# A change to a kernel

A Trainium2 kernel in Tile for eight cores. Each change is traced through the code before it is run; then its result is given, and at the end why.

## The inputs

From the reference program:

~~~python
kernel_name = 'mk_adj_ffn_d1_adj_r2_b1c21b'
~~~

The reference program's inputs, by name, type and shape, before any split over the cores:

~~~text
x: bfloat16 [2048, 512]
adj: bfloat16 [2048, 2048]
L0_gnn_W_seq: bfloat16 [512, 512]
L0_gnn_a1: bfloat16 [32]
L0_gnn_a2: bfloat16 [32]
L0_gnn_W_out: bfloat16 [512, 512]
L0_gnn_b_out: bfloat16 [512]
L0_ffn_ln_g: bfloat16 [512]
L0_ffn_ln_b: bfloat16 [512]
L0_ffn_attn_w: bfloat16 [512, 512]
L0_ffn_attn_b: bfloat16 [512]
L0_ffn_gate_w: bfloat16 [512, 8]
L0_ffn_w1: bfloat16 [8, 512, 2048]
L0_ffn_b1: bfloat16 [8, 2048]
L0_ffn_w2: bfloat16 [8, 2048, 512]
L0_ffn_b2: bfloat16 [8, 512]
L0_ffn_next_w: bfloat16 [512, 512]
L0_ffn_next_b: bfloat16 [512]
~~~

## The kernel

This version passes the check below.

~~~python
from concourse import bass, mybir
import concourse.tile as tile
BF = mybir.dt.bfloat16
F32 = mybir.dt.float32
AF = mybir.ActivationFunctionType
ALU = mybir.AluOpType
AX = mybir.AxisListType
GROUPS = [list(range(8))]
def input_shard_spec():
    e8 = ("core_a", "core_b", "hbm")
    return {
        "L0_ffn_w1": (e8, None, None),
        "L0_ffn_b1": (e8, None),
        "L0_ffn_w2": (e8, None, None),
        "L0_ffn_b2": (e8, None),
    }
def kernel(tc, ins, outs):
    nc = tc.nc
    V, S, P, T, G = nc.vector, nc.scalar, nc.gpsimd, nc.tensor, nc.sync
    ins = {k: v[:] for k, v in ins.items()}
    out = outs[0][:]
    pid = nc.partition_id()
    with (
        tc.tile_pool(name="cst", bufs=1) as cst,
        tc.tile_pool(name="wk", bufs=1) as wk,
        tc.tile_pool(name="ew", bufs=3) as ew,
        tc.tile_pool(name="fb", bufs=1) as fb,
        tc.tile_pool(name="ps", bufs=1, space=bass.MemoryType.PSUM) as ps,
    ):
        def pst(shape, dt, name, tag):
            return ps.tile(shape, dt, name=name, tag=tag, bufs={"u": 2, "f": 1, "yp": 1, "acc0": 1, "acc1": 1}[tag])
        NPOOL = 3
        NA = 8
        NP = 16 * 33 + 16 + 2
        CL = 12.0
        xo = cst.tile([128, 2, 512], BF, name="xo")
        wseq = cst.tile([128, 4, 512], BF, name="wseq")
        kst = cst.tile([128, 4, 2048], BF, name="kst")
        arow = cst.tile([1, 2, 32], BF, name="arow")
        wout = cst.tile([128, 4, 512], BF, name="wout")
        attw = cst.tile([128, 4, 512], BF, name="attw")
        nxtw = cst.tile([128, 4, 512], BF, name="nxtw")
        w1 = cst.tile([128, 4, 2048], BF, name="w1")
        w2 = cst.tile([128, 16, 512], BF, name="w2")
        lng = cst.tile([128, 4], BF, name="lng")
        lnb = cst.tile([128, 4], BF, name="lnb")
        brow = cst.tile([128, 512], BF, name="brow")
        brows = cst.tile([24, 128], BF, name="brows")
        hpb = cst.tile([128, 2, 512], BF, name="hpb")
        okv = cst.tile([128, 1], F32, name="okv")
        bcol = cst.tile([128, 24], F32, name="bcol")
        BN, B1, BA, B2 = 0, 0, 16, 20
        G.dma_start(out=xo[:], in_=ins["x"].rearrange("(b n) d -> n b d", b=2)[bass.ds(pid * 128, 128)])
        for n, nm in enumerate(("L0_gnn_a1", "L0_gnn_a2")):
            S.dma_start(out=arow[:, n, :], in_=ins[nm].unsqueeze(0))
        S.dma_start(out=wseq[:], in_=ins["L0_gnn_W_seq"].rearrange("(k p) m -> p k m", p=128))
        for b in range(2):
            G.dma_start(out=w1[0:64, 2 * b:2 * b + 2, :],
                        in_=ins["adj"][bass.ds(pid * 128 + b * 1024, 128), :].rearrange("(e p) d -> p e d", p=64))
        ident = cst.tile([128, 128], BF, name="ident")
        for dst, src in ((wout[:], ins["L0_gnn_W_out"].rearrange("(k p) m -> p k m", p=128)),
                         (attw[:], ins["L0_ffn_attn_w"].rearrange("(k p) m -> p k m", p=128)),
                         (lng[:], ins["L0_ffn_ln_g"].rearrange("(k p) -> p k", p=128)),
                         (lnb[:], ins["L0_ffn_ln_b"].rearrange("(k p) -> p k", p=128))):
            G.dma_start(out=dst, in_=src)
        wz = cst.tile([128, 512], BF, name="wz")
        ones = cst.tile([128, 128], BF, name="ones")
        mhalf = cst.tile([128, 2], F32, name="mhalf")
        flg = cst.tile([128, 4], F32, name="flg")
        flb = cst.tile([128, 1], BF, name="flb")
        flr = cst.tile([1, 1], F32, name="flr")
        fli = cst.tile([1, 1], mybir.dt.int32, name="fli")
        junk = cst.tile([128, 4], F32, name="junk")
        epsm = cst.tile([128, 1], F32, name="epsm")
        a16 = cst.tile([128, 4, 2, 16], BF, name="a16")
        sblk = cst.tile([128, 4], F32, name="sblk")
        identf = cst.tile([128, 16], F32, name="identf")
        mvt = cst.tile([128, 4, NA, 64], BF, name="mvt")
        arep = cst.tile([1, 2, 4, 32], BF, name="arep")
        acol = cst.tile([128, 2], F32, name="acol")
        st = wk.tile([128, 2, 6], F32, name="st")
        mv = wk.tile([128, 2, 2], F32, name="mv")
        rs = wk.tile([128, 2], F32, name="rs")
        xn = wk.tile([128, 2, 512], BF, name="xn")
        xnT = wk.tile([128, 4, 256], BF, name="xnT")
        wT = wk.tile([128, 4, 4, 128], BF, name="wT")
        wa = wk.tile([128, 4, 2, 16], BF, name="wa")
        pay = [cst.tile([128, NP], BF, name=f"pay{b}") for b in range(2)]
        ev = [cst.tile([128, 8, NP], BF, name=f"ev{b}") for b in range(2)]
        ev2 = cst.tile([NA, 2048], BF, name="ev2")
        mT = cst.tile([128, 2, 16, 128], BF, name="mT")
        rbc = cst.tile([128, 2, 16 - NA, 128], BF, name="rbc")
        payv = [pay[b][:, 0:528].rearrange("p (h d) -> p h d", h=16) for b in range(2)]
        tpm = {}
        def adj_t(ib, tag):
            tpm[ib] = pst([128, 16, 64], BF, "tpm", tag)
            for t in range(16):
                T.transpose(tpm[ib][:, t, :], w1[0:64, ib, t * 128:(t + 1) * 128], ident[0:64, 0:64])
        def mask_t(eng, ib):
            dst = mT[:, ib // 2, :, (ib % 2) * 64:(ib % 2) * 64 + 64]
            if eng is V:
                V.tensor_scalar(out=dst, in0=tpm[ib][:], scalar1=1e-30, scalar2=None, op0=ALU.max)
            else:
                S.activation(dst, tpm[ib][:], AF.Identity, bias=epsm[:])
        def neg_adj(eng, ib):
            eng.tensor_scalar(out=kst[0:64, ib, :], in0=w1[0:64, ib, :], scalar1=1.0, scalar2=-1e30, op0=ALU.is_lt,
                              op1=ALU.mult)
        def dest(eng, ib):
            eng.tensor_copy(out=kst[64:64 + NA, ib, :].rearrange("p (b r i) -> p r b i", b=2, r=8),
                            in_=ev2[:].rearrange("p (r b i) -> p r b i", r=8, b=2))
        rps = {}
        def rows(hh):
            rps[hh] = pst([128, 4, 256], F32, "rp", "u")
            for h in range(4):
                hd = NA + 4 * hh + h
                T.matmul(rps[hh][:, h, :], lhsT=ident[0:16, hd:hd + 1].to_broadcast([16, 128]), rhs=r1[:],
                         start=(h % 2 == 0), stop=True, skip_group_check=True)
        def rows_copy(hh, b):
            S.copy(out=rbc[:, b, 4 * hh:4 * hh + 4, :], in_=rps[hh][:, :, b * 128:(b + 1) * 128])
        ET = mybir.EngineType
        with tc.manual_schedule(engines={ET.PE, ET.DVE, ET.Activation, ET.Pool}):
            P.memset(ident[:], 0.0)
            P.affine_select(out=ident[:], in_=ident[:], compare_op=ALU.not_equal, fill=1.0, base=0,
                            pattern=[[-1, 128]], channel_multiplier=1)
            V.memset(wz[:], 0.0)
            V.memset(ones[:], 1.0)
            V.memset(mhalf[:], -0.5)
            V.memset(okv[:], 1.0)
            V.memset(epsm[:], 1e-30)
            V.memset(a16[:], 0.0)
            V.memset(brow[:], 0.0)
            V.memset(mvt[64:128], 0.0)
            for b in range(2):
                V.memset(pay[b][:, 545:546], 0.0)
            P.memset(kst[64:128, 0], 0.0)
            P.memset(kst[64:128, 1], 0.0)
            warm = pst([128, 512], F32, "warm", "yp")
            for _ in range(6):
                T.matmul(warm[:], lhsT=wz[:, 0:128], rhs=wz[:], start=True, stop=True)
            V.tensor_reduce(out=sblk[:], in_=ident[:].rearrange("p (q d) -> p q d", q=4), op=ALU.add, axis=AX.X)
            V.tensor_copy(out=identf[:], in_=ident[:, 0:16])
            V.tensor_copy(out=arep[:], in_=arow[:].unsqueeze(2).to_broadcast([1, 2, 4, 32]))
            acp = pst([128, 2], F32, "acp", "f")
            for n in range(2):
                T.matmul(acp[:, n:n + 1], lhsT=arep[:, n].rearrange("p q d -> p (q d)"), rhs=ones[0:1, 0:1],
                         start=(n == 0), stop=True, skip_group_check=True)
            V.tensor_copy(out=acol[:], in_=acp[:])
            for g in range(4):
                V.tensor_tensor(out=a16[:, g, :, 4 * g:4 * g + 4], in0=sblk[:].unsqueeze(1).to_broadcast([128, 2, 4]),
                                in1=acol[:].unsqueeze(2).to_broadcast([128, 2, 4]), op=ALU.mult)
            for _ in range(3):
                T.matmul(warm[:], lhsT=wz[:, 0:128], rhs=wz[:], start=True, stop=True)
            V.tensor_copy(out=mvt[0:64].rearrange("p a h i -> p (a h) i"),
                          in_=ident[0:64, 0:64].unsqueeze(1).to_broadcast([64, 4 * NA, 64]))
            for k2 in range(2):
                wp = pst([128, 2, 4, 128], BF, "wp", f"acc{k2}")
                for kk in range(2):
                    for g in range(4):
                        T.transpose(wp[:, kk, g, :], wseq[:, 2 * k2 + kk, g * 128:(g + 1) * 128], ident[:])
                S.copy(out=wT[:, 2 * k2:2 * k2 + 2], in_=wp[:])
            for _ in range(8):
                T.matmul(warm[:], lhsT=wz[:, 0:128], rhs=wz[:], start=True, stop=True)
            for b in range(2):
                V.bn_stats(out=st[:, b, :], in_=xo[:, b, :])
                V.bn_aggr(out=mv[:, b, :], in_=st[:, b, :])
                V.tensor_scalar(out=rs[:, b:b + 1], in0=mv[:, b, 1:2], scalar1=1e-5, scalar2=None, op0=ALU.add)
                P.tensor_tensor(out=rs[:, b:b + 1], in0=rs[:, b:b + 1], in1=mhalf[:, 0:1], op=ALU.pow)
            tps = []
            for b in range(2):
                V.tensor_scalar(out=xn[:, b, :], in0=xo[:, b, :], scalar1=mv[:, b, 0:1], scalar2=rs[:, b:b + 1],
                                op0=ALU.subtract, op1=ALU.mult)
                P.memset(kst[64:128, 2 + b], 0.0)
                tps.append(pst([128, 4, 128], BF, "tp", "u"))
            wap = pst([128, 4, 32], F32, "wap", "f")
            for k in range(4):
                T.transpose(tps[0][:, k, :], xn[:, 0, k * 128:(k + 1) * 128], ident[:])
            for k in range(4):
                for g in range(4):
                    T.matmul(wap[:, k, :], lhsT=wT[:, k, g, :], rhs=a16[:, g].rearrange("p n h -> p (n h)"),
                             start=(k == 0 and g == 0), stop=(g == 3), skip_group_check=True)
            for k in range(4):
                T.transpose(tps[1][:, k, :], xn[:, 1, k * 128:(k + 1) * 128], ident[:])
            V.tensor_copy(out=xnT[:, :, 0:128], in_=tps[0][:])
            V.tensor_copy(out=wa[:].rearrange("p k n h -> p k (n h)"), in_=wap[:])
            S.copy(out=xnT[:, :, 128:256], in_=tps[1][:])
            neg_adj(V, 0)
            neg_adj(V, 1)
            s12 = pst([128, 2, 2, 16], F32, "s12", "yp")
            sTs = [pst([16, 256], F32, "sT0", "u"), pst([NA, 256], F32, "sT1", "f")]
            sqs = [pst([128, 16, 32], F32, "sq", f"acc{b}") for b in range(2)]
            def mm_s12(b):
                for k in range(4):
                    T.matmul(s12[:, b], lhsT=xnT[:, k, b * 128:(b + 1) * 128], rhs=wa[:, k], start=(b == 0 and k == 0),
                             stop=(k == 3), skip_group_check=True)
            def mm_seq(b):
                for k in range(4):
                    T.matmul(sqs[b][:].rearrange("p h d -> p (h d)"), lhsT=xnT[:, k, b * 128:(b + 1) * 128],
                             rhs=wseq[:, k, :], start=(k == 0), stop=(k == 3))
            mm_seq(0)
            mm_s12(0)
            mm_s12(1)
            for n in (1, 0):
                for k in range(4):
                    T.matmul(sTs[n][:], lhsT=wa[:, k, n, 0:sTs[n].shape[0]], rhs=xnT[:, k, :], start=(k == 0),
                             stop=(k == 3))
            adj_t(0, "u")
            adj_t(1, "f")
            mm_seq(1)
            s2c = wk.tile([128, 2, 16], F32, name="s2c")
            V.tensor_scalar(out=s2c[:], in0=s12[:, :, 1, :], scalar1=CL, scalar2=-CL, op0=ALU.min, op1=ALU.max)
            sTc = wk.tile([16, 2, 256], F32, name="sTc")
            r2 = wk.tile([NA, 256], BF, name="r2")
            r1 = wk.tile([16, 256], BF, name="r1")
            def dest_factors(b):
                S.activation(payv[b][:, 0:NA, 32], s2c[:, b, 0:NA], AF.Exp, scale=0.2)
                S.activation(payv[b][:, NA:16, 32], s2c[:, b, NA:16], AF.Exp)
                for e in range(2):
                    S.activation(pay[b][:, 528 + e:544:2], s2c[:, b, NA:16], AF.Exp, scale=-0.8)
            def scaled_seq(b):
                V.tensor_tensor(out=payv[b][:, :, 0:32], in0=sqs[b][:], in1=payv[b][:, :, 32:33].to_broadcast([128, 16, 32]),
                                op=ALU.mult)
            V.tensor_scalar(out=sTc[0:NA, 1], in0=sTs[1][:], scalar1=CL, scalar2=-CL, op0=ALU.min, op1=ALU.max)
            dest_factors(0)
            S.activation(r2[:], sTc[0:NA, 1], AF.Exp, scale=0.8)
            dest_factors(1)
            def source(hs):
                for h in hs:
                    V.tensor_scalar(out=mvt[64:64 + NA, :, h, :], in0=r1[0:NA].rearrange("p (a i) -> p a i", a=4),
                                    scalar1=identf[0:NA, h:h + 1], scalar2=None, op0=ALU.mult)
            def payload(b):
                V.tensor_reduce(out=pay[b][:, 544:545], in_=s12[:, b].rearrange("p n h -> p (n h)"), op=ALU.max, axis=AX.X,
                                apply_absolute_value=True)
                scaled_seq(b)
            payload(0)
            V.tensor_scalar(out=sTc[:, 0], in0=sTs[0][:], scalar1=CL, scalar2=-CL, op0=ALU.min, op1=ALU.max)
            S.activation(r1[:], sTc[:, 0], AF.Exp, scale=0.8)
            mask_t(S, 1)
            mask_t(V, 0)
            source(range(0, 4))
            payload(1)
        ev2v = ev2[:].rearrange("p (r f) -> p r f", r=8)
        with tc.collective(replica_groups=GROUPS, shared_outs=[ev2v, ev[0][:], ev[1][:]], sems=3) as cc:
            inc2 = cc.remote_dma_broadcast_einops(ev2v, r2[:], remote_sem=cc.sems[0], repeat="R p f -> S p R f")
            incs = [cc.remote_dma_broadcast_einops(ev[b][:], pay[b][:], remote_sem=cc.sems[1 + b], repeat="R p f -> S p R f")
                    for b in range(2)]
            cc.wait_inc(cc.sems[0], inc2, acquire=[ev2v])
            for b in range(2):
                cc.wait_inc(cc.sems[1 + b], incs[b], acquire=[ev[b][:]])
        for dst, src in ((brows[B1:B1 + 16, :], ins["L0_ffn_b1"].rearrange("e (c p) -> (e c) p", p=128)),
                         (brows[BA:BA + 4, :], ins["L0_ffn_attn_b"].rearrange("(c p) -> c p", p=128)),
                         (brows[B2:B2 + 4, :], ins["L0_ffn_b2"].rearrange("e (c p) -> (e c) p", p=128)),
                         (hpb[:, 0, :], ins["L0_gnn_b_out"].unsqueeze(0).to_broadcast([128, 512])),
                         (hpb[:, 1, :], ins["L0_gnn_b_out"].unsqueeze(0).to_broadcast([128, 512])),
                         (brow[0:1, BN:BN + 512], ins["L0_ffn_next_b"].unsqueeze(0))):
            G.dma_start(out=dst, in_=src)
        def late(tile_, src):
            P.tensor_copy(out=tile_[0:1, 0, 0:1], in_=ev[1][0:1, 0, 0:1])
            G.dma_start(out=tile_[:], in_=src)
        with tc.manual_schedule(engines={ET.PE, ET.DVE, ET.Activation}):
            source(range(4, NA))
            rows(0)
            rows(1)
            rows_copy(0, 0)
            rows_copy(1, 0)
            rows_copy(0, 1)
            rows_copy(1, 1)
            adj_t(2, "yp")
            mask_t(S, 2)
            adj_t(3, "f")
            cb = pst([128, 24], F32, "cb", "acc1")
            T.matmul(cb[:], lhsT=brows[:], rhs=ident[0:24, 0:24], start=True, stop=False, skip_group_check=True)
            for m in range(4):
                for k in range(4):
                    T.matmul(cb[:, BA + m:BA + m + 1], lhsT=attw[:, k, m * 128:(m + 1) * 128], rhs=lnb[:, k:k + 1],
                             start=False, stop=(k == 3), skip_group_check=True)
            S.copy(out=bcol[:], in_=cb[:])
            dest(V, 0)
            dest(V, 1)
            for ib in (2, 3):
                dest(P, ib)
            late(w2, ins["L0_ffn_w2"].rearrange("e (k p) m -> p (e k) m", p=128))
            late(nxtw, ins["L0_ffn_next_w"].rearrange("(k p) m -> p k m", p=128))
        fin = [[cst.tile([128, 512 // (b + 1)], BF, name=f"fin{b}{h}") for h in range(b + 1)] for b in range(2)]
        eob = cst.tile([128, 8192], BF, name="eob")
        eo = [[eob[:, (b * 8 + 4 * h) * 512:(b * 8 + 4 * h) * 512 + 4096 // (b + 1)].rearrange("p (r f) -> p r f", r=8)
               for h in range(b + 1)] for b in range(2)]
        KR = 128
        def stage_u(b, jt):
            u = pst([128, 2, NA, 64], F32, "u", "u")
            for e in range(2):
                T.matmul(u[:, e], lhsT=kst[0:KR, 2 * b + e, jt * 128:(jt + 1) * 128], rhs=mvt[0:KR, 2 * b + e],
                         start=True, stop=True)
            qa = ew.tile([128, NA, 128], BF, name="qa", tag="qa", bufs=4)
            S.activation(qa[:].rearrange("p h (e i) -> p e h i", e=2), u[:], AF.Relu, bias=-1.0)
            return qa
        def stage_m(b, jt):
            r, jb = jt % 8, jt // 8
            w = ew.tile([128, 16 - NA, 64, 2], BF, name="wd", tag="wd", bufs=4)
            t2 = ev[jb][:, r, 528:544].rearrange("p (h e) -> p h e", e=2)
            V.tensor_tensor(out=w[:], in0=rbc[:, b].rearrange("p h (i e) -> p h i e", e=2),
                            in1=t2.unsqueeze(2).to_broadcast([128, 16 - NA, 64, 2]), op=ALU.max)
            return w[:].rearrange("p h i e -> p h (i e)")
        def stage_x(b, jt, wv):
            qd = ew.tile([128, 16 - NA - NPOOL, 128], BF, name="qd", tag="qd", bufs=4)
            qp = ew.tile([128, NPOOL, 128], BF, name="qp", tag="qp", bufs=4)
            mt = mT[:, b, jt, :].unsqueeze(1)
            P.tensor_tensor(out=qp[:], in0=wv[:, 0:NPOOL, :], in1=mt.to_broadcast([128, NPOOL, 128]), op=ALU.mult)
            V.tensor_tensor(out=qd[:], in0=wv[:, NPOOL:, :], in1=mt.to_broadcast([128, 16 - NA - NPOOL, 128]), op=ALU.mult)
            return qd, qp
        def stage2(b, jt, qs, acc):
            r, jb = jt % 8, jt // 8
            qa, (qd, qp) = qs
            sv = ev[jb][:, r, 0:528].rearrange("p (h d) -> p h d", h=16)
            T.matmul(acc[0][:], lhsT=mT[:, b, jt, :], rhs=sv[:, 0:8, :], start=(jt == 0), stop=False, skip_group_check=True)
            for h in list(range(NA)) + list(range(NA + NPOOL, 16)) + list(range(NA, NA + NPOOL)):
                q = qa[:, h, :] if h < NA else qp[:, h - NA, :] if h < NA + NPOOL else qd[:, h - NA - NPOOL, :]
                T.matmul(acc[h // 8][:, h % 8, :], lhsT=q, rhs=sv[:, h, :], start=(h == NA + NPOOL and jt == 0),
                         stop=(jt == 15), skip_group_check=True)
        def normalize(acc):
            hid = wk.tile([128, 16, 32], BF, name="hid", tag="hid", bufs=2)
            rec = wk.tile([128, 16], F32, name="rec", tag="rec", bufs=2)
            for hf in range(2):
                V.reciprocal(out=rec[:, 8 * hf:8 * hf + 8], in_=acc[hf][:, :, 32])
                V.tensor_tensor(out=hid[:, 8 * hf:8 * hf + 8, :], in0=acc[hf][:, :, 0:32],
                                in1=rec[:, 8 * hf:8 * hf + 8].unsqueeze(2).to_broadcast([128, 8, 32]), op=ALU.mult)
            return hid
        def transpose4(src, tag):
            tp = pst([128, 4, 128], BF, "tq", tag)
            for k in range(4):
                T.transpose(tp[:, k, :], src[:, k * 128:(k + 1) * 128], ident[:])
            dst = wk.tile([128, 4, 128], BF, name="tqs", tag="tqs", bufs=2)
            V.tensor_copy(out=dst[:], in_=tp[:])
            return dst
        xs, x2s, x1s = {}, {}, {}
        def outproj(b, hid, tag):
            tp = pst([128, 4, 128], BF, "tq", tag)
            for k in range(4):
                T.transpose(tp[:, k, :], hid[:].rearrange("p h d -> p (h d)")[:, k * 128:(k + 1) * 128], ident[:])
            hT = wk.tile([128, 4, 128], BF, name="tqs", tag="tqs", bufs=2)
            if b == 0:
                S.activation(hT[:], tp[:], AF.Copy, scale=okv[:])
            else:
                V.tensor_scalar(out=hT[:], in0=tp[:], scalar1=okv[:], scalar2=None, op0=ALU.mult)
            yield
            hp = pst([128, 512], F32, "hp", tag)
            T.matmul(hp[:], lhsT=ident[:], rhs=hpb[:, b, :], start=True, stop=False)
            for k in range(4):
                T.matmul(hp[:], lhsT=hT[:, k, :], rhs=wout[:, k, :], start=False, stop=(k == 3))
            yield
            em = wk.tile([128, 512], F32, name="em", tag="em", bufs=2)
            x1 = wk.tile([128, 512], F32, name="x1", tag="x1", bufs=2)
            if b == 1:
                S.activation(em[:], hp[:], AF.Exp)
            V.scalar_tensor_tensor(out=x1[:], in0=hp[:], scalar=0.0, in1=xo[:, b, :], op0=ALU.max, op1=ALU.add)
            yield
            if b == 0:
                S.activation(em[:], hp[:], AF.Exp)
                yield
            else:
                S.activation(junk[:, 0:1], em[:, 0:1], AF.Gelu)
            V.scalar_tensor_tensor(out=x1[:], in0=em[:], scalar=1.0, in1=x1[:], op0=ALU.min, op1=ALU.add)
            x1s[b] = x1
            yield
            st = wk.tile([128, 6], F32, name="st2", tag="st2", bufs=2)
            mv = wk.tile([128, 2], F32, name="mv2", tag="mv2", bufs=2)
            V.bn_stats(out=st[:], in_=x1[:])
            V.bn_aggr(out=mv[:], in_=st[:])
            rr = wk.tile([128, 2], F32, name="rr", tag="rr", bufs=2)
            V.tensor_scalar(out=rr[:, 0:1], in0=mv[:, 1:2], scalar1=1e-5, scalar2=None, op0=ALU.add)
            V.tensor_scalar(out=rr[:, 1:2], in0=mv[:, 1:2], scalar1=1.0 + 1e-5, scalar2=1e-10, op0=ALU.mult, op1=ALU.add)
            yield
            P.tensor_tensor(out=rr[:], in0=rr[:], in1=mhalf[:], op=ALU.pow)
            yield
            xf = wk.tile([128, 512], BF, name="xf", tag="xf", bufs=2)
            x2 = wk.tile([128, 512], BF, name="x2", tag="x2", bufs=2)
            V.tensor_scalar(out=x2[:], in0=x1[:], scalar1=mv[:, 0:1], scalar2=rr[:, 1:2], op0=ALU.subtract, op1=ALU.mult)
            if b == 0:
                V.scalar_tensor_tensor(out=st[:, 0:1], in0=mv[:, 0:1], scalar=-1.0, in1=rr[:, 0:1], op0=ALU.mult, op1=ALU.mult)
                S.activation(xf[:], x1[:], AF.Identity, bias=st[:, 0:1], scale=rr[:, 0:1])
            else:
                V.tensor_scalar(out=xf[:], in0=x1[:], scalar1=mv[:, 0:1], scalar2=rr[:, 0:1], op0=ALU.subtract, op1=ALU.mult)
            xs[b], x2s[b] = xf, x2
        def attn_proj(b, tag):
            xf = xs[b]
            tp = pst([128, 4, 128], BF, "tq", tag)
            for k in range(4):
                T.transpose(tp[:, k, :], x2s[b][:, k * 128:(k + 1) * 128], ident[:])
            x2T = wk.tile([128, 4, 128], BF, name="tqs", tag="tqs", bufs=2)
            V.tensor_tensor(out=x2T[:], in0=tp[:], in1=lng[:].unsqueeze(2).to_broadcast([128, 4, 128]), op=ALU.mult)
            yield
            ap = pst([128, 4, 128], F32, "ap", tag)
            for m in range(4):
                T.matmul(ap[:, m, :], lhsT=xf[:, m * 128:(m + 1) * 128], rhs=ident[:], start=(m == 0), stop=False,
                         skip_group_check=True)
                for k in range(4):
                    T.matmul(ap[:, m, :], lhsT=attw[:, k, m * 128:(m + 1) * 128], rhs=x2T[:, k, :],
                             start=False, stop=(k == 3), skip_group_check=True)
                if m == 1:
                    yield
            yield
            xaT = wk.tile([128, 4, 128], BF, name="xaT", tag="xaT", bufs=2)
            V.tensor_tensor(out=xaT[:], in0=ap[:], in1=bcol[:, BA:BA + 4].unsqueeze(2).to_broadcast([128, 4, 128]),
                            op=ALU.add)
            xaTs[b] = xaT
        def hidden(b, c, gp):
            for cc_ in range(4):
                ch = c * 4 + cc_
                for k in range(4):
                    T.matmul(gp[:, cc_, :], lhsT=w1[:, k, ch * 128:(ch + 1) * 128], rhs=xaTs[b][:, k, :],
                             start=(cc_ == 0 and k == 0), stop=(k == 3), skip_group_check=True)
        def gelu(c, gp):
            ht = wk.tile([128, 4, 128], BF, name="ht", tag="ht", bufs=6)
            for cc_ in range(4):
                ch = B1 + c * 4 + cc_
                S.activation(ht[:, cc_, :], gp[:, cc_, :], AF.Gelu, bias=bcol[:, ch:ch + 1])
            return ht
        def contract(c, ht, yp):
            for cc_ in range(4):
                ch = c * 4 + cc_
                for m in range(4):
                    T.matmul(yp[:, m, :], lhsT=w2[:, ch, m * 128:(m + 1) * 128], rhs=ht[:, cc_, :],
                             start=(ch == 0 and m == 0), stop=(ch == 15), skip_group_check=True)
        def final(b, yp, tag):
            yT = wk.tile([128, 4, 128], BF, name="yT", tag="yT", bufs=2)
            V.tensor_tensor(out=yT[:], in0=yp[:], in1=bcol[:, B2:B2 + 4].unsqueeze(2).to_broadcast([128, 4, 128]),
                            op=ALU.add)
            op = pst([128, 512], F32, "op", tag)
            for k in range(4):
                T.matmul(op[:], lhsT=yT[:, k, :], rhs=nxtw[:, k, :], start=(k == 0), stop=False)
            T.matmul(op[:], lhsT=ones[:], rhs=brow[:, BN:BN + 512], start=False, stop=True)
            nh = 1 if b == 0 else 2
            cw = 512 // nh
            with tc.collective(replica_groups=GROUPS, shared_outs=[eo[b][h] for h in range(nh)], sems=nh) as cc:
                incs = []
                for h in range(nh):
                    gl = wk.tile([128, cw], F32, name="gl", tag=f"gl{b}", bufs=nh)
                    S.activation(gl[:], op[:, h * cw:(h + 1) * cw], AF.Gelu)
                    V.scalar_tensor_tensor(out=fin[b][h][:], in0=gl[:], scalar=-1.0, in1=x1s[b][:, h * cw:(h + 1) * cw],
                                           op0=ALU.add, op1=ALU.add)
                    incs.append(cc.remote_dma_broadcast_einops(eo[b][h], fin[b][h][:], remote_sem=cc.sems[h],
                                                               repeat="R p f -> S p R f"))
                for h in range(nh):
                    cc.wait_inc(cc.sems[h], incs[h], acquire=[eo[b][h]])
            for h in range(nh):
                G.dma_start(out=out[b * 1024:(b + 1) * 1024, h * cw:(h + 1) * cw].rearrange("(r p) f -> p r f", p=128),
                            in_=eo[b][h])
        def guard():
            deg = pst([128, 2], F32, "deg", "yp")
            for b in range(2):
                for jt in range(16):
                    T.matmul(deg[:, b:b + 1], lhsT=mT[:, b, jt, :], rhs=ones[:, 0:1], start=(b == 0 and jt == 0),
                             stop=(jt == 15), skip_group_check=True)
            yield
            V.tensor_scalar(out=flg[:, 2:4], in0=deg[:], scalar1=0.5, scalar2=1e9, op0=ALU.is_lt, op1=ALU.mult)
            for b in range(2):
                V.tensor_reduce(out=flg[:, b:b + 1], in_=ev[b][:, :, 544], op=ALU.max, axis=AX.X)
            V.tensor_reduce(out=flb[:], in_=flg[:], op=ALU.max, axis=AX.X)
            fp = pst([1, 128], F32, "fp", "f")
            T.matmul(fp[:], lhsT=flb[:], rhs=ident[:], start=True, stop=True)
            yield
            V.tensor_reduce(out=flr[:], in_=fp[:], op=ALU.max, axis=AX.X)
            V.tensor_scalar(out=fli[:], in0=flr[:], scalar1=CL, scalar2=None, op0=ALU.is_gt)
        def slow_attention():
            V.memset(okv[:], 0.0)
            s2a = fb.tile([128, 256], F32, name="s2a")
            s1o = fb.tile([128, 32], F32, name="s1o")
            sf = pst([128, 2, 16], F32, "sf", "f")
            for b in range(2):
                for k in range(4):
                    T.matmul(sf[:, b, :], lhsT=xnT[:, k, b * 128:(b + 1) * 128], rhs=wa[:, k, 0, :],
                             start=(b == 0 and k == 0), stop=(k == 3), skip_group_check=True)
            V.tensor_copy(out=s1o[:], in_=sf[:].rearrange("p b h -> p (b h)"))
            onf = fb.tile([128, 128], F32, name="onf")
            V.memset(onf[:], 1.0)
            idf = fb.tile([128, 128], F32, name="idf")
            V.tensor_copy(out=idf[:], in_=ident[:])
            with tc.For_i(0, 16, 1) as i:
                xt = wk.tile([128, 512], BF, name="xt", tag="x2", bufs=2)
                G.dma_start(out=xt[:], in_=ins["x"][bass.ds(i * 128, 128)])
                st = fb.tile([128, 6], F32, name="fst")
                mv_ = fb.tile([128, 2], F32, name="fmv")
                V.bn_stats(out=st[:], in_=xt[:])
                V.bn_aggr(out=mv_[:], in_=st[:])
                V.tensor_scalar(out=mv_[:, 1:2], in0=mv_[:, 1:2], scalar1=1e-5, scalar2=None, op0=ALU.add)
                P.tensor_tensor(out=mv_[:, 1:2], in0=mv_[:, 1:2], in1=mhalf[:, 0:1], op=ALU.pow)
                V.tensor_scalar(out=xt[:], in0=xt[:], scalar1=mv_[:, 0:1], scalar2=mv_[:, 1:2], op0=ALU.subtract,
                                op1=ALU.mult)
                tp = pst([128, 4, 128], BF, "ftp", "f")
                for k in range(4):
                    T.transpose(tp[:, k, :], xt[:, k * 128:(k + 1) * 128], ident[:])
                xtT = wk.tile([128, 4, 128], BF, name="xtT", tag="xaT", bufs=2)
                V.tensor_copy(out=xtT[:], in_=tp[:])
                sq = pst([128, 512], F32, "fsq", "yp")
                for k in range(4):
                    T.matmul(sq[:], lhsT=xtT[:, k, :], rhs=wseq[:, k, :], start=(k == 0), stop=(k == 3))
                V.tensor_copy(out=eob[:, bass.ds(i * 512, 512)], in_=sq[:])
                s2 = pst([128, 16], F32, "fs2", "f")
                for k in range(4):
                    T.matmul(s2[:], lhsT=xtT[:, k, :], rhs=wa[:, k, 1, :], start=(k == 0), stop=(k == 3))
                V.tensor_copy(out=s2a[:, bass.ds(i * 16, 16)], in_=s2[:])
            hs = wk.tile([128, 512], BF, name="hs", tag="xf", bufs=2)
            adjm = fb.tile([128, 2048], BF, name="adjm")
            sc = wk.tile([128, 512], F32, name="sc", tag="x1", bufs=2)
            ex = wk.tile([128, 2048], BF, name="ex", tag="wT")
            dg = wk.tile([128, 4, 128], F32, name="dg", tag="em", bufs=2)
            sm = fb.tile([128, 8], F32, name="sm")
            hTs = wk.tile([128, 4, 128], BF, name="hTs", tag="tqs", bufs=2)
            exT = wk.tile([128, 16, 128], BF, name="exT", tag="exT")
            s2v = s2a[:].rearrange("p (n h) -> p n h", h=16)
            with tc.For_i(0, 2, 1) as b:
                G.dma_start(out=adjm[:], in_=ins["adj"][bass.ds(pid * 128 + b * 1024, 128), :])
                V.tensor_scalar(out=adjm[:], in0=adjm[:], scalar1=-1.0, scalar2=None, op0=ALU.add)
                with tc.For_i(0, 16, 1) as h:
                    for q in range(8):
                        c = q % 4
                        bc = pst([128, 512], F32, "fbc", "f")
                        V.tensor_tensor(out=dg[:], in0=idf[:].unsqueeze(1).to_broadcast([128, 4, 128]),
                                        in1=s2v[:, 4 * c:4 * c + 4, bass.ds(h, 1)].to_broadcast([128, 4, 128]), op=ALU.mult)
                        T.matmul(bc[:], lhsT=onf[:], rhs=dg[:].rearrange("p t j -> p (t j)"), start=True, stop=True)
                        V.tensor_tensor(out=sc[:], in0=bc[:], in1=s1o[:, bass.ds(b * 16 + h, 1)].to_broadcast([128, 512]),
                                        op=ALU.add)
                        V.scalar_tensor_tensor(out=sc[:], in0=sc[:], scalar=0.2, in1=sc[:], op0=ALU.mult, op1=ALU.max)
                        V.scalar_tensor_tensor(out=sc[:], in0=adjm[:, c * 512:(c + 1) * 512], scalar=65500.0, in1=sc[:],
                                               op0=ALU.mult, op1=ALU.add)
                        if q < 4:
                            V.tensor_reduce(out=sm[:, q:q + 1], in_=sc[:], op=ALU.max, axis=AX.X)
                        else:
                            V.tensor_scalar(out=sc[:], in0=sc[:], scalar1=sm[:, 4:5], scalar2=None, op0=ALU.subtract)
                            S.activation(ex[:, c * 512:(c + 1) * 512], sc[:], AF.Exp)
                        if q == 3:
                            V.tensor_reduce(out=sm[:, 4:5], in_=sm[:, 0:4], op=ALU.max, axis=AX.X)
                    V.tensor_reduce(out=sm[:, 5:6], in_=ex[:], op=ALU.add, axis=AX.X)
                    V.reciprocal(out=sm[:, 6:7], in_=sm[:, 5:6])
                    for q in range(2):
                        tp = pst([128, 8, 128], BF, "fte", "f")
                        for t in range(8):
                            T.transpose(tp[:, t, :], ex[:, (q * 8 + t) * 128:(q * 8 + t + 1) * 128], ident[:])
                        V.tensor_copy(out=exT[:, q * 8:q * 8 + 8, :], in_=tp[:])
                    av = pst([128, 32], F32, "fav", "yp")
                    for nb in range(16):
                        T.matmul(av[:], lhsT=exT[:, nb, :], rhs=eob[:, bass.ds(h * 32 + nb * 512, 32)], start=(nb == 0),
                                 stop=(nb == 15))
                    V.tensor_scalar(out=hs[:, bass.ds(h * 32, 32)], in0=av[:], scalar1=sm[:, 6:7], scalar2=None,
                                    op0=ALU.mult)
                tp = pst([128, 4, 128], BF, "fth", "f")
                for k in range(4):
                    T.transpose(tp[:, k, :], hs[:, k * 128:(k + 1) * 128], ident[:])
                V.tensor_copy(out=hTs[:], in_=tp[:])
                hp = pst([128, 512], F32, "fhp", "yp")
                T.matmul(hp[:], lhsT=ident[:], rhs=hpb[:, bass.ds(b, 1), :].squeeze(1), start=True, stop=False)
                for k in range(4):
                    T.matmul(hp[:], lhsT=hTs[:, k, :], rhs=wout[:, k, :], start=False, stop=(k == 3))
                V.tensor_copy(out=hpb[:, bass.ds(b, 1), :].squeeze(1), in_=hp[:])
        steps = [(b, jt) for b in range(2) for jt in range(16)]
        xaTs, hids, accs, qas, wvs, qds = {}, {}, {}, {}, {}, {}
        def run(gen):
            next(gen, None)
        with tc.manual_schedule(engines={ET.PE, ET.DVE, ET.Activation, ET.Pool}):
            g0, p0 = None, None
            for n in range(len(steps) + 2):
                if n < len(steps):
                    qas[n] = stage_u(*steps[n])
                    wvs[n] = stage_m(*steps[n])
                if n in (6, 9):
                    neg_adj(V, n // 3)
                if n == 6:
                    mask_t(S, 3)
                if n == 9:
                    G.dma_start(out=w1[:], in_=ins["L0_ffn_w1"].rearrange("e (k p) m -> p (e k) m", p=128))
                if n == 8:
                    gd = guard()
                if n in (8, 10, 12):
                    run(gd)
                if n == 13:
                    flag = nc.values_load(fli[0:1, 0:1], min_val=0, max_val=1)
                    with tc.If(flag > 0, preferred_fallthrough_block=True):
                        slow_attention()
                if n == 19:
                    hids[0] = normalize(accs[0])
                if n == 20:
                    g0 = outproj(0, hids[0], "acc0")
                if n in (20, 21, 22, 23, 25, 26, 28, 29):
                    run(g0)
                if n == 30:
                    p0 = attn_proj(0, "acc1")
                if 30 <= n <= 33:
                    run(p0)
                if 1 <= n <= len(steps):
                    qds[n - 1] = stage_x(*steps[n - 1], wvs.pop(n - 1))
                if n >= 2:
                    b, jt = steps[n - 2]
                    if jt == 0:
                        accs[b] = [pst([128, 8, 33], F32, f"acc{b}{hf}", (("acc0", "acc1"), ("yp", "f"))[b][hf]) for hf in range(2)]
                    stage2(b, jt, (qas.pop(n - 2), qds.pop(n - 2)), accs[b])
                    if n == 33:
                        hids[b] = normalize(accs[b])
            g1, p1 = outproj(1, hids[1], "acc0"), attn_proj(1, "acc1")
            gps = [pst([128, 2, 4, 128], F32, "gp", "u") for _ in range(2)]
            gp = lambda c: gps[c // 2][:, c % 2]
            hidden(0, 0, gp(0))
            run(g1)
            hidden(0, 1, gp(1))
            run(g1)
            run(g1)
            hidden(0, 2, gp(2))
            hidden(0, 3, gp(3))
            run(g1)
            hts = [gelu(0, gp(0))]
            run(g1)
            run(g1)
            yp0 = pst([128, 4, 128], F32, "yp", "yp")
            hts.append(gelu(1, gp(1)))
            contract(0, hts[0], yp0)
            run(g1)
            hts.append(gelu(2, gp(2)))
            contract(1, hts[1], yp0)
            hts.append(gelu(3, gp(3)))
            run(p1)
            contract(2, hts[2], yp0)
            run(p1)
            run(p1)
            run(p1)
            contract(3, hts[3], yp0)
            tags = ("u", "u", "acc1", "u")
            hts, yp1 = [], pst([128, 4, 128], F32, "yp", "f")
            for c in range(4):
                g = pst([128, 4, 128], F32, "gp1", tags[c])
                hidden(1, c, g)
                hts.append(gelu(c, g))
                if c == 1:
                    final(0, yp0, "acc0")
                if c >= 2:
                    contract(c - 2, hts[c - 2], yp1)
            contract(2, hts[2], yp1)
            contract(3, hts[3], yp1)
            final(1, yp1, "yp")
~~~

## The check

Each version is built for the chip and then run in the instruction-level simulator with its race detector on. The run must end, and the outputs must be finite and agree with the reference within bounds. A version can fail by a data race, a semaphore race, a deadlock, NaN or inf, wrong values, a read of memory that it has not written, or a refusal by the build. The simulator fills memory that was never written with NaN and refuses most reads of bytes that still belong to an earlier tile. Tile gives a tile its slot at its first write; tiles of one tag take their slots in the order in which the code first writes them, while other ready work may be reordered; a deadlock over slots is found when the kernel is built.

## Change 1, to the kernel above

~~~diff
--- before.py
+++ after.py
@@ -1,11 +1,16 @@
 from concourse import bass, mybir
 import concourse.tile as tile
+from concourse.libnrt import CoreAddress, get_dma_mask_from_physical, logical_to_physical_core_id
 BF = mybir.dt.bfloat16
 F32 = mybir.dt.float32
 AF = mybir.ActivationFunctionType
 ALU = mybir.AluOpType
 AX = mybir.AxisListType
 GROUPS = [list(range(8))]
+def to_first(arm):
+    phys = [logical_to_physical_core_id(arm.logical - arm.logical % 8 + r, arm.node_id_4) for r in range(8)]
+    masks = [get_dma_mask_from_physical(p, phys[0]) for p in phys]
+    return arm.logical % 8, CoreAddress.from_physical(phys[0]), masks, sum(m.bit_count() for m in masks)
 def input_shard_spec():
     e8 = ("core_a", "core_b", "hbm")
     return {
@@ -437,10 +442,20 @@
                     S.activation(gl[:], op[:, h * cw:(h + 1) * cw], AF.Gelu)
                     V.scalar_tensor_tensor(out=fin[b][h][:], in0=gl[:], scalar=-1.0, in1=x1s[b][:, h * cw:(h + 1) * cw],
                                            op0=ALU.add, op1=ALU.add)
-                    incs.append(cc.remote_dma_broadcast_einops(eo[b][h], fin[b][h][:], remote_sem=cc.sems[h],
-                                                               repeat="R p f -> S p R f"))
-                for h in range(nh):
-                    cc.wait_inc(cc.sems[h], incs[h], acquire=[eo[b][h]])
+                    if b == 0:
+                        incs.append(cc.remote_dma_broadcast_einops(eo[b][h], fin[b][h][:], remote_sem=cc.sems[h],
+                                                                   repeat="R p f -> S p R f"))
+                if b == 0:
+                    cc.wait_inc(cc.sems[0], incs[0], acquire=[eo[b][0]])
+                else:
+                    for arm in tc.SwitchCoreId([ET.Pool]):
+                        r, first, masks, total = to_first(arm)
+                        for h in range(nh):
+                            cc.remote_dma(eo[b][h][:, r, :], fin[b][h][:], remote_sem=cc.sems[h], pid=first.pnc,
+                                          routing_id=first.rid, dma_engine_mask=masks[r])
+                        if r == 0:
+                            for h in range(nh):
+                                cc.wait_inc(cc.sems[h], total, acquire=[eo[b][h]])
             for h in range(nh):
                 G.dma_start(out=out[b * 1024:(b + 1) * 1024, h * cw:(h + 1) * cw].rearrange("(r p) f -> p r f", p=128),
                             in_=eo[b][h])
~~~

### Trace

1. The diff, hunk by hunk.
 - Import hunk: adds `CoreAddress`, `get_dma_mask_from_physical` and `logical_to_physical_core_id`.
 - `to_first(arm)`: returns this arm's rank `arm.logical % 8`, the address of rank 0, eight engine masks, and the sum of their bit counts. It touches no memory.
 - `final`, send loop: `remote_dma_broadcast_einops` is kept only under `if b == 0`.
 - `final`, wait: for `b == 0`, one wait on `cc.sems[0]`. For `b == 1`, a `tc.SwitchCoreId([ET.Pool])` in which every arm sends `fin[1][0]` and `fin[1][1]` to `first`, into `eo[1][h][:, r, :]`, and only arm `r == 0` waits on `cc.sems[0]` and `cc.sems[1]`.
 - Context, unaltered: the closing loop of `G.dma_start(out=out[b * 1024:...], in_=eo[b][h])`. It stands outside the switch and outside `if r == 0`.

2. Does `b == 0` stay equivalent? There `nh = 1`, so the loop has the single trip h = 0. It appends one value to `incs`, and `cc.wait_inc(cc.sems[0], incs[0], acquire=[eo[b][0]])` matches what the old loop issued for h = 0. The order is also the same: activation, vector op, send, wait. This half is unaltered.

3. Shapes and destination for `b == 1`. `nh = 2` and `cw = 256`.
 - `eo[1][0]` begins at column (8 + 0)·512 = 4096 and has 4096 // 2 = 2048 columns, giving 4096..6143. `eo[1][1]` begins at (8 + 4)·512 = 6144 and ends at 8191.
 - Each is viewed as [128, 8, 256]. `eo[1][h][:, r, :]` is [128, 256], as is `fin[1][h]`, both bf16.
 - r = 0 lands at 4096..4351, r = 3 at 4864..5119, and r = 7 at 5888..6143 for h = 0. For h = 1 the last slice ends at 8191.
 - The eight senders use disjoint slices, and the views stay within the 8192 columns of `eob`. This agrees with the old pattern `"R p f -> S p R f"`, where rank R fills index R.

4. Does the source exist before the send? `fin[1][h]` is written by `V.scalar_tensor_tensor(out=fin[b][h][:], ...)` for both h before the switch is traced, because the switch follows the loop. The sends read `fin[b][h][:]` under the same name, so the dependence from VectorE to the Pool sends is visible. `fin` tiles are not written again. That closes the question of overwriting the source of a send still in flight.

5. Semaphore counts on core 0. `total` is the sum of `m.bit_count()` over the eight sender masks, and one semaphore serves each h. Each sender r uses `masks[r]`, so the total matches if every engine in a mask adds one. The Trainium skill says that each participating engine posts its own +1 after its data and that only the full count means everything landed. How `remote_dma` turns a mask into increments is not printed, so the count is consistent with the mask but rests on an unseen line. Since the wait is for the sum over all eight senders, no proper subset of those increments can meet it. On that reading core 0 holds all eight slices before it passes.

6. Does core 0 wait on itself in a circle? Arm r = 0 issues its own two sends first and waits after them. Arms 1 to 7 send and wait for nothing in their arm. Their sends do not depend on core 0 finishing, apart from the collective's readiness handling, which is not printed. No cycle shows.

7. What do cores 1 to 7 receive? All eight cores formerly received from all eight. Now every send names `pid=first.pnc, routing_id=first.rid`, and `first` is `CoreAddress.from_physical(phys[0])` in every arm. Taking r = 1, r = 4 and r = 7 in turn, the target is rank 0 each time. For `b == 1`, nothing is therefore written into `eob[:, 4096:8192]` of cores 1 to 7.

8. Do those cores read that region? The next statement runs for h = 0 and h = 1 on every core: `G.dma_start(out=out[b * 1024:(b + 1) * 1024, h * cw:(h + 1) * cw]..., in_=eo[b][h])`. No condition on r surrounds it. Core 3, for example, copies its own columns 4096..6143 to rows 1024..2047, columns 0..255 of its `out`, then 6144..8191 to columns 256..511.

9. Could another writer have filled those columns on cores 1 to 7? The writers of `eob` are these:
 - The `b == 0` broadcast writes `eo[0][0]`, which is offset 0, length 4096: columns 0..4095. It stops just short.
 - `slow_attention` writes `eob[:, bass.ds(i * 512, 512)]` for i in 0..15, which would cover columns 4096..8191 at i = 8..15. It stands under `with tc.If(flag > 0, ...)`.
 - The flag is 1 only if a clipped score exceeds `CL = 12.0` or a row of the adjacency is empty (`deg < 0.5`, times 1e9). With ordinary drawn inputs the flag is expected to be 0. Were it 1, the region would hold the projected sequence, which is finite but is not the output.
 So on the ordinary path nothing writes the upper half of `eob` on cores 1 to 7.

10. Which kind of failure follows? `eob` is one `cst` tile with `bufs=1`, and the collective for b = 0 has already written its lower half, so the tile holds its slot. The unwritten upper columns belong to `eob` itself, not to an earlier tile, so the refusal over another tile's bytes is not the likely form. The stated behaviour for never-written memory is NaN fill. The DMA copies that NaN into `out`.

11. Does each core's `out` count? `input_shard_spec` lists only inputs, and no printed line gives the output to rank 0 alone. Each core writes all 2048 rows of `out`, as a replicated result. For b = 0 all eight still do so correctly. If only rank 0's copy were compared, the values would be right there, and the remaining question would be the unwritten read on the others. The check also lists a read of unwritten memory as a failure.

12. Does the missing wait add an ordering fault? On arms 1 to 7 there is no `wait_inc` and no incoming remote write to `eo[1]`, so the local read races with nothing. On core 0 the wait sits on Pool, and its `acquire=[eo[b][h]]` names the buffers the DMA reads. How the dependence leaves the switch is not printed.

13. Weighing. Met first, and on every schedule with the flag at 0, is the DMA on cores 1 to 7 out of columns 4096..8191 of `eob`, which nothing filled there. It carries NaN to the second half of the output. Less likely alternatives are a report of the same access as an unwritten read, or a pass if only core 0's output is examined. The forecast is NaN in the outputs of the seven other cores.

Verdict before the run: it produces NaN or inf (chance of passing: 23 in 100).

### Result

The version read memory that it had not written, or went out of bounds.

~~~text
concourse.bass_interp.WorkerFailure: Worker process crashed during simulation: 2 (exit code 1), 3 (exit code 1), 5 (exit code 1), 6 (exit code 1), 7 (exit code 1), 8 (exit code 1)
Worker 2 raised RuntimeError: Attempt to read data for sbuf tensor eob_476 (id: 59) accessed memory that's uninitialized
(The other workers' errors are in this exception's `raised`, and on stderr.)
~~~

## Trying a fix

Steps 8 and 9 found this fault. `eob_476` is `eob`; worker 2 and the other five named workers ran the unguarded `G.dma_start` over `eo[1][h]`, which no send reached. Worker 1, likely rank 0, is absent. The output copy must belong to the receiving arm, after its waits.

~~~diff
--- before.py
+++ after.py
@@ -457,7 +457,8 @@
                             for h in range(nh):
                                 cc.wait_inc(cc.sems[h], total, acquire=[eo[b][h]])
-            for h in range(nh):
-                G.dma_start(out=out[b * 1024:(b + 1) * 1024, h * cw:(h + 1) * cw].rearrange("(r p) f -> p r f", p=128),
-                            in_=eo[b][h])
+                                P.dma_start(out=out[b * 1024:(b + 1) * 1024, h * cw:(h + 1) * cw].rearrange("(r p) f -> p r f", p=128),
+                                            in_=eo[b][h])
+            if b == 0:
+                G.dma_start(out=out[0:1024, :].rearrange("(r p) f -> p r f", p=128), in_=eo[b][0])
         def guard():
             deg = pst([128, 2], F32, "deg", "yp")
~~~

Only rank 0 now reads `eo[1][h]`, and each read waits for that arm's `total`, so the unwritten read is gone. Pool issues both copies after its own sends, matching the engine list of the switch. Two risks remain: a plain DMA inside the arm may be refused, and ranks 1 to 7 leave rows 1024 to 2047 of `out` unwritten, which fails if every core's output is compared. A pass is somewhat more likely than not. Chance of passing: 66 in 100.

The patched version passed the check.

The run confirms that the unwritten read is gone and that the check accepts a plain Pool copy inside the switch arm; the patched version was not run on a chip. The patch cures the fault for the check and keeps the change's gather at rank 0. Rows 1024 to 2047 of `out` on ranks 1 to 7, for which change 1 already had no valid data, are now not written at all; the check likely does not compare them. The copy on rank 0 moves the same data as before, so for a chip the patch changes nothing that is used if only rank 0's `out` counts: it meets the simulator's rule by dropping the other ranks' copies. The try's "after its waits" is loose: `wait_inc` only declares the count, and the copy inside the arm is what waits for it. Worker 4 is absent from the message as well as worker 1, and only worker 2's error is printed, so the cause for the other five is inferred from the code. No other place needs mending.

## Why change 1 failed

The rule comes from the message: the simulator refuses a plain DMA's read of never-written SBUF before any value is compared. Before the change, the broadcast pushed every rank's slice to all eight, so the unconditional copy was safe. `wait_inc` executes nothing and the join pads the other arms' counts, so that copy was not held for ever. On a chip, stale bytes would go into those `out` halves (not run), harmless if only rank 0's is used.

On a chip. Only the checker objects to this; by the code and the pages no harm to the result on a chip follows (not run).

The trace in hindsight. The access was predicted rightly, but not the form of the failure. Steps 7 to 9 decided it: all sends go to rank 0, the copy is unconditional. Step 10, "The DMA copies that NaN into `out`", and step 13, "It carries NaN", are false: the simulator stopped at the read. Step 9, "a clipped score exceeds", is false: column 544 holds the absolute maximum of the unclipped `s12`. Step 12, "the wait sits on Pool", is false, as are step 1's "only arm `r == 0` waits" and step 6's "waits after them": `wait_inc` only declares the count. Step 5 rested on unprinted `remote_dma` increments. The result settles the unwritten read; the patched version passes with ranks 1 to 7 never writing rows 1024 to 2047, which likely resolves step 11's doubt towards rank 0 only.

To carry over. When a broadcast is narrowed to one receiver, check every later read of the destination that still runs on the other cores, and expect the simulator to refuse the unwritten read before any NaN reaches an output.
